# A change to a kernel

A Trainium2 kernel in raw Bass. Each change is traced through the code before it is run; then its result is given, and at the end why.

## The inputs

From the reference program:

~~~python
kernel_name = 'mk_cond_seq_d2_seqx_r4_29cc88'
~~~

The reference program's inputs, by name, type and shape:

~~~text
x: float32 [2, 1024, 288]
cond_1152: float32 [2, 288]
L0_cond_P: float32 [288, 64]
L0_cond_W: float32 [2016, 288]
L0_cond_b: float32 [2016]
L1_cond_qkv_w: float32 [288, 864]
L1_cond_qkv_b: float32 [864]
L1_cond_proj_w: float32 [288, 288]
L1_cond_proj_b: float32 [288]
L1_cond_fc1_w: float32 [288, 1152]
L1_cond_fc1_b: float32 [1152]
L1_cond_fc2_w: float32 [1152, 288]
L1_cond_fc2_b: float32 [288]
L1_cond_ada_w: float32 [288, 1728]
L1_cond_ada_b: float32 [1728]
~~~

## The kernel

This version passes the check below. Parts that the changes do not touch are left out, as marked.

~~~python
from contextlib import ExitStack
import concourse.bass as bass
from concourse import mybir
F32 = mybir.dt.float32
F16 = mybir.dt.float16
ALU = mybir.AluOpType
ACT = mybir.ActivationFunctionType
AX = mybir.AxisListType
B, T, D = 2, 1024, 288
R = 64
H, DH = 16, 18
MLP = 4 * D
P = 128
NT = B * T // P
CH = 512
NCH = B * T // CH
TPC = CH // P
BLK = ((0, 128), (128, 128), (256, 32))
NF = MLP // P
NSKEW = R * (R - 1) // 2
WTILES = 16
WROWS = NSKEW // WTILES
SQUARINGS = 16
FINE = 64.0
EPS = 1e-6
def build(nc, x, c, pmat, wskew, bskew, qkv_w, qkv_b, proj_w, proj_b, fc1_w, fc1_b, fc2_w, fc2_b, ada_w, ada_b, out):
    with ExitStack() as ctx:
        def sb(name, shape, dt=F32):
            return ctx.enter_context(nc.sbuf_tensor(name, shape, dt))
        def sem(name):
            return ctx.enter_context(nc.semaphore(name))
        psum = ctx.enter_context(nc.psum_tensor("psum", [P, 8, 512], F32))
        bank = [psum[:, i, :] for i in range(8)]
        X = sb("X", [P, NT, D])
        big = sb("big", [P, 22528])
        WL = big[0:WROWS, 0:WTILES * D].rearrange("p (t n) -> p t n", t=WTILES)
        o = WTILES * D
        ZT = big[:, 0:T]
        ROT = big[:, T:T + D]
        AD = big[:, T + D:T + 3 * D].rearrange("p (g n) -> p g n", g=2)
        ADA = big[:, o:o + 18 * D].rearrange("p (b n) -> p b n", b=3)
        o += 18 * D
        SWP = big[:, o:o + 3 * D].rearrange("p (b n) -> p b n", b=3)
# ... lines 44 to 46 left out
        SCB = big[0:WROWS, o:o + 2 * D].rearrange("p (b n) -> p b n", b=B)
        o += 6 * D
        SB2 = big[0:1, o:o + D]
        assert o + D <= 22528 - 3 * B * T
        XT = big[:, 22528 - 3 * B * T:22528].rearrange("p (b t) -> p b t", b=3)
        stage = sb("stage", [P, 18 * D])
        SWQ = stage[:, 0:9 * D].rearrange("p (b n) -> p b n", b=3)
        SW2 = stage[:, 9 * D:18 * D].rearrange("p (b n) -> p b n", b=NF)
        JUNK = stage[0:WROWS, 11 * D:15 * D].rearrange("p (a n) -> p a n", a=4)
        WQ = sb("WQ", [P, 5, 3 * D], F16)
        WP = sb("WP", [P, 5, D], F16)
# ... lines 58 to 60 left out
        GATE = sb("GATE", [P, 2, B, D])
        MOD = sb("MOD", [P, 4, 3, B])
        ident = sb("ident", [P, P])
        ones = sb("ones", [P, P])
        scratch = sb("scratch", [P, 9320])
        used = [0]
        def part(rows, *dims):
            n = 1
            for d in dims:
                n *= d
            a = scratch[0:rows, used[0]:used[0] + n]
            used[0] += n
            if len(dims) == 2:
                a = a.rearrange("p (a b) -> p a b", a=dims[0])
            if len(dims) == 3:
                a = a.rearrange("p (a b c) -> p a b c", a=dims[0], b=dims[1])
            return a
        VR = part(WROWS, 2, B, WTILES)
        BR = part(WROWS, WTILES)
        ADAB = part(1, 6 * D)
        SC32 = part(P, 3, 32)
        below = part(R, R)
        lowrow = sb("lowrow", [P, 1])
        TWO = part(P, P)
        II = part(P, P)
        PS = part(P, 3, R)
        PT2 = part(P, D)
        CT = part(P, 3, B)
        SC = part(P, 3, 3, B)
        G = part(R, 2 * R)
        A = part(R, R)
        RI = part(R, R)
        SG = part(R, R)
        RHO = part(R, R)
        ROWS = part(R, 4, R)
        CG = part(R, R)
        CA = part(R, R)
        RA = part(R, R)
        DJ = part(R, 2, R)
        dg = part(R, 8)
        V2 = part(P, R)
        UP = part(R, B, R)
        NEGI = part(R, R)
        XX = part(P, 2 * R)
        YY = part(P, 2, 2 * R)
        T1 = part(P, R)
        NTs = part(P, R)
        ST = sb("ST", [P, 2, 8, NT])
        MV = sb("MV", [P, 2, NT, 2])
        BN = sb("BN", [P, 2, 6])
        FOUR = sb("FOUR", [1, P], F16)
        SELV = sb("SELV", [P, DH], F16)
        MX = sb("MX", [P, NCH, 64])
        MR = sb("MR", [P, NCH, 64], F16)
        RD = sb("RD", [P, 2, 16])
        o = 0
        DX = D + 64
        XN = scratch[:, o:o + 2 * TPC * DX].rearrange("p (a t n) -> p a t n", a=2, t=TPC)
        o += 2 * TPC * DX
        T32 = scratch[:, o:o + 2 * CH].rearrange("p (a n) -> p a n", a=2)
        VG = scratch[:, o:o + 2 * CH].rearrange("p (a g d) -> p a g d", a=2, g=16)
        o += 2 * CH
        OT = [scratch[:, o + a_ * 5 * CH // 2:o + a_ * 5 * CH // 2 + CH] for a_ in range(2)]
        HT = scratch[:, o:o + 5 * CH].bitcast(F16).rearrange("p (a s n) -> p a s n", a=2, s=5)
        o += 5 * CH
        QS = scratch[:, o:o + 4 * CH].bitcast(F16).rearrange("p (a s n) -> p a s n", a=4, s=2)
        assert o + 4 * CH <= 9320
        QKT = [big[:, 14336:22528].bitcast(F16).rearrange("p (w c) -> p w c", w=2),
               big[:, 0:8192].bitcast(F16).rearrange("p (w c) -> p w c", w=2)]
        VT = big[:, 8192:12288].bitcast(F16)
        E = big[:, 12288:12288 + 3 * CH].rearrange("p (a n) -> p a n", a=3)
        CST = big[:, 12288 + 3 * CH:14336].bitcast(F16)
        MASKQ, MASKK = CST[0:8, 0:CH], CST[0:9, CH:2 * CH]
        AO = stage[:, 0:NT * D].rearrange("p (b a e c d) -> p b a e c d", b=B, a=8, e=2, c=8)
        GT = [big[:, 0:NF * CH].bitcast(F16).rearrange("p (s f n) -> p s f n", s=2, f=NF),
              big[:, NF * CH:2 * NF * CH].bitcast(F16).rearrange("p (s f n) -> p s f n", s=2, f=NF)]
        G32 = big[:, 2 * NF * CH:2 * NF * CH + 2 * CH].rearrange("p (a n) -> p a n", a=2)
        YT = big[:, 2 * (NF + 1) * CH:2 * (NF + 1) * CH + 6 * D].rearrange("p (a n) -> p a n", a=6)
        vd = nc.dram_tensor("skew_entries", [B, NSKEW], F32, kind="Internal").ap()
        qkd = nc.dram_tensor("qkv_halves", [2, NCH, 3 * D, CH], F16, kind="Internal").ap()
        in_p, in_c, in_w, in_br, in_ada, in_adab = (sem(n) for n in ("in_p", "in_c", "in_w", "in_br", "in_ada", "in_adab"))
        in_wq, in_wp, in_w1, in_w2 = (sem(n) for n in ("in_wq", "in_wp", "in_w1", "in_w2"))
        in_x = [sem(f"in_x{i}") for i in range(NCH)]
# ... lines 144 to 175 left out
        s_ready, exp_done = sem("s_ready"), sem("exp_done")
        vg_psum, vg_ready, pv_ready, o_sum, o_norm = (sem(n) for n in ("vg_psum", "vg_ready", "pv_ready", "o_sum", "o_norm"))
        proj_ready, proj_mul, x_mid = sem("proj_ready"), sem("proj_mul"), sem("x_mid")
        fc1_ready, gelu_sb, g_high, g_low = sem("fc1_ready"), sem("gelu_sb"), sem("g_high"), sem("g_low")
        fc2_ready, y_mul, y_ready = sem("fc2_ready"), sem("y_mul"), sem("y_ready")
        y_out = [sem(f"y_out{i}") for i in range(6)]
        xn_main = sem("xn_main")
        vg_clear, ot_ready, o_turned = sem("vg_clear"), sem("ot_ready"), sem("o_turned")
        PIV = [bank[0], bank[1]]
        AROW = [bank[2], bank[5]]
        FILL = [bank[3], bank[4]]
        EXPM = bank[6]
        MISC = bank[7]
        SPREAD = [MISC, EXPM]
        work = ["P'", (0, 0), (0, 1), (0, 2), (2, 0), (2, 1), (2, 2), (1, 0), (0, 3), (1, 1), (1, 2), (3, 0), (3, 1), (3, 2),
                "ada 0", "ada 1", (1, 3), "mod"]
        ADA_ROWS = ((0, 1, 3, 4), (2, 5))
        FG = len(work)
        NFILL = FG + 4
        XDONE = [work.index((i + 2, 2)) + 1 for i in range(2)]
        pieces = []
        for n, w in enumerate(work):
            pieces += [(n, p_) for p_ in range({"P'": 2, "mod": 1}.get(w, 4 if w[0] == "a" else 6 if w[1] == 3 else 4))]
        last_piece = {n: i for i, (n, _) in enumerate(pieces)}
        FIRST = 4
        PER = 2
        ROWS_AT = 4
        V_AT = 6
        V_PER = 2
        EXP_AT = 43
        NEXP = 3 + SQUARINGS
        LAG = 2
        assert FIRST + len(pieces) // PER < R + LAG and EXP_AT + NEXP + 2 < R + LAG
        TURN1_AT = 4
        TURN_AT = 2
        def modulated(n):
            return n if n < NCH else n - NCH
        TRB = [bank[0], bank[1]]
        QB = [bank[2], bank[5], bank[6]]
        MXB, SB, VB, PO, OB = [bank[3], bank[4]], [bank[0], bank[1]], bank[2], [bank[5], bank[6]], bank[7]
        FB = [bank[2], bank[3], bank[4]]
        YB = [bank[5], bank[6]]
        PARTS = ((0, 0, P), (1, 1, P), (2, 0, P), (3, 1, P), (0, 2, P), (1, 3, P), (4, 4, 98))
        MT = [(126 * m, min(126, 3 * D - 126 * m)) for m in range(7)]
        NQ = len(MT)
        UNITS = 16 * NCH
        QSCALE = 8.0
        MROW = 16.0
        MASK = (240.0, -60000.0)
        HALVES = 3 * DH
        MROWS = HALVES + 8
        LEAD = 32
        AHEAD = (2, 2, 2, 2, 2, 3, 3)
        assert sum(AHEAD) == 16 and len(AHEAD) == NQ and LEAD == 2 * 16
        NORMS = [(0, TPC * n, TPC) for n in range(NCH)] + [(1, 8 * b, 8) for b in range(B)]
        BEHIND = 2
        def operand(n, w, u, g, rows):
            r = R * (n % 2)
            return QKT[n // 2][r:r + rows, w, 4 * u + g:4 * u + g + 64 * P - 63:64]
        block = ctx.enter_context(nc.Block())
        @block.sync
        def _(sp):
            for b, (r0, n) in enumerate(BLK):
                sp.dma_start(PS[0:n, b, :], pmat[r0:r0 + n, :]).then_inc(in_p, 16)
            sp.wait_ge(ct_clear, 1)
            for b, (r0, n) in enumerate(BLK):
                sp.dma_start(CT[0:n, b, :], c[:, r0:r0 + n].rearrange("b p -> p b"), allow_slow_non_contiguous=True).then_inc(in_c, 16)
            sp.dma_start(WL, wskew.rearrange("(p t) n -> p t n", p=WROWS)).then_inc(in_w, 16)
            for i in (0, 2, 1, 3):
                b, a = divmod(TPC * i, 8)
                sp.dma_start(X[:, TPC * i:TPC * i + TPC, :], x[b].rearrange("(p a) d -> p a d", a=8)[:, a:a + TPC, :]).then_inc(in_x[i], 16)
            sp.dma_start(BR, bskew.rearrange("(p t) -> p t", p=WROWS)).then_inc(in_br, 16)
            def staged(w, bias, dst, s_):
                sp.dma_start(dst[:, 0:2, :], w[0:2 * P, :].rearrange("(b p) n -> p b n", p=P)).then_inc(s_, 16)
                for g in range(3):
                    sp.dma_start(dst[32 * g:32 * g + 32, 2, :], w[2 * P:D, :]).then_inc(s_, 16)
                for g in range(2):
                    sp.dma_start(dst[96 + g:97 + g, 2, :], bias.rearrange("(a n) -> a n", a=1)).then_inc(s_, 16)
            staged(qkv_w, qkv_b, SWQ, in_wq)
            sp.dma_start(ADAB[:, :], ada_b.rearrange("(a n) -> a n", a=1)).then_inc(in_adab, 16)
            for b, (r0, n) in enumerate(BLK):
                sp.dma_start(ADA[0:n, b, :], ada_w[r0:r0 + n, :]).then_inc(in_ada, 16)
            sp.wait_ge(v_all, 1)
            sp.dma_start(vd.rearrange("b (p t) -> p b t", p=WROWS), VR[:, 1]).then_inc(v_out_done, 16)
            sp.wait_ge(v_out_done, 16)
            sp.wait_ge(up_clear, 1)
            for i in range(R - 1):
                at = i * (2 * R - 1 - i) // 2
                sp.dma_start(UP[i:i + 1, :, i + 1:R], vd[:, at:at + R - 1 - i].unsqueeze(0),
                             allow_slow_non_contiguous=True).then_inc(up_in, 16)
            sp.dma_start(SW2, fc2_w.rearrange("(b p) n -> p b n", p=P)).then_inc(in_w2, 16)
            sp.dma_start(SB2[:, :], fc2_b.rearrange("(a n) -> a n", a=1)).then_inc(in_w2, 16)
            staged(proj_w, proj_b, SWP, in_wp)
            staged(fc1_w, fc1_b, SW1, in_w1)
            def halves_out(n):
                for m, (f0, k) in enumerate(MT):
                    idx = NQ * n + m
                    sp.wait_ge(qk_low, idx + 1)
                    sp.dma_start(qkd[:, n, f0:f0 + k, :].rearrange("c f n -> f c n"), QS[0:k, idx % 4, :, :]).then_inc(qk_out[idx % 4], 16)
                for j in range(4):
                    sp.wait_ge(qk_out[j], 16 * len(range(j, NQ * (n + 1), 4)))
            def rows_in(dst, r, n, half, w, s_):
                sp.dma_start(dst[r:r + DH, :].rearrange("p (h c) -> p h c", h=H),
                             qkd[half, n, D * w:D * w + D, :].rearrange("(h d) c -> d h c", h=H)).then_inc(s_, 16)
            def qk_rows(n):
                for w, halves in ((0, (0, 1, 0)), (1, (0, 0, 1))):
                    for c_, half in enumerate(halves):
                        rows_in(QKT[n // 2][:, w, :], R * (n % 2) + DH * c_, n, half, w, qk_in[n])
            def v_rows(n):
                for half in range(2):
                    rows_in(VT, R * (n % 2) + DH * half, n, half, 2, v_in[n])
            def const_rows(n):
                r = R * (n % 2) + HALVES
                for w, k, src in ((0, 8, MASKQ), (1, 9, MASKK)):
                    sp.dma_start(QKT[n // 2][r:r + k, w, :].rearrange("p (h c) -> p h c", h=H),
                                 src.unsqueeze(1).broadcast_to([k, H, CH])).then_inc(att_rows[n // 2], 16)
            def max_row(n):
                sp.wait_ge(mx_half, n + 1)
                r = R * (n % 2) + MROWS
                sp.dma_start(QKT[n // 2][r:r + 1, 0, :].rearrange("p (j u) -> p j u", j=P), MR[:, n, :]).then_inc(max_in[n], 16)
            sp.wait_ge(att_const, 1)
            sp.wait_ge(fill_done, FG)
            const_rows(0)
            const_rows(1)
# ... lines 300 to 326 left out
        def _(pool):
            steps = [0]
            def chain(ins):
                steps[0] += 1
                ins.then_inc(pool_step, 1)
                pool.wait_ge(pool_step, steps[0])
# ... lines 333 to 337 left out
            chain(pool.affine_select(out=below[:, :], in_=below[:, :], compare_op=ALU.is_gt, fill=0.0, base=0,
                                     pattern=[[-1, R]], channel_multiplier=1))
            chain(pool.memset(SC32[:, :, :], 0.0))
            chain(pool.memset(ones[:, :], 1.0))
            pool.tensor_copy(G[:, R:2 * R], ident[0:R, 0:R]).then_inc(consts, 1)
            pool.wait_ge(consts, 1)
# ... lines 344 to 377 left out
            for dst, value, keep in ((MASKQ, MASK[0], ALU.is_equal), (MASKK[0:8], MASK[1], ALU.not_equal)):
                chain(pool.memset(dst, value))
                sel = pool.affine_select(out=dst.rearrange("p (m c) -> p m c", m=8), in_=dst.rearrange("p (m c) -> p m c", m=8),
                                         compare_op=keep, fill=0.0, base=0, pattern=[[-1, 8], [0, 64]], channel_multiplier=1)
                chain(sel) if dst is MASKQ else sel.then_inc(att_const, 1)
            for t in range(NT):
                pool.wait_ge(proj_mul, t + 1)
                pool.tensor_tensor(X[:, t, :], X[:, t, :], YT[:, t % 6, :], ALU.add).then_inc(x_mid, 1)
        @block.tensor
        def _(pe):
            pe.wait_ge(consts, 1)
            pe.wait_ge(in_p, 48)
            for b, (r0, n) in enumerate(BLK):
                mm = pe.matmul(MISC[0:R, 0:R], PS[0:n, b, :], PS[0:n, b, :], start=(b == 0), stop=(b == 2))
            mm.then_inc(gram, 1)
            def filler(n, p_):
                f = FILL[n % 2]
                if p_ == 0 and n >= 2:
                    pe.wait_ge(fill_done, n - 1)
                if work[n] == "P'":
                    for b, (r0, k) in enumerate(BLK):
                        mm = pe.matmul(f[R * p_:R * p_ + R, r0:r0 + k], PS[0:k, b, :], ident[0:k, 0:k], start=True, stop=True)
                elif work[n] == "mod":
                    pe.wait_ge(fill_done, work.index("ada 0") + 1)
                    for b, (r0, k) in enumerate(BLK):
                        mm = pe.transpose(f[0:k, P * b:P * b + P], AD[:, 0, r0:r0 + k], ident[:, :])
                elif work[n][0] == "a":
                    if p_ == 0:
                        pe.wait_ge(in_ada, 48)
                        pe.wait_ge(in_adab, 16)
                        pe.wait_ge(silu, 1)
                    for j, v in enumerate(ADA_ROWS[int(work[n][-1])]):
                        o_, cols = f[32 * j:32 * j + 32, 0:D], slice(D * v, D * v + D)
                        if p_ < 3:
                            k = BLK[p_][1]
                            mm = pe.matmul(o_, SC32[0:k, p_, :], ADA[0:k, p_, cols], start=(p_ == 0), stop=False)
                        else:
                            mm = pe.matmul(o_, ones[0:1, 0:32], ADAB[:, cols], start=False, stop=True)
                elif work[n][1] < 3:
                    i, b = work[n]
                    if b == 0 and p_ == 0:
                        pe.wait_ge(in_x[i], 16)
                    r0, k = BLK[b]
                    mm = pe.transpose(f[0:k, P * p_:P * p_ + P], X[:, TPC * i + p_, r0:r0 + k], ident[:, :])
                else:
                    i = work[n][0]
                    if p_ == 0:
                        pe.wait_ge(fill_done, XDONE[i])
                    half, b = divmod(p_, 3)
                    r0, k = BLK[b]
                    for h in range(2):
                        c0 = CH * (i + 2 * h) + CH // 2 * half
                        mm = pe.matmul(f[R * h:R * h + R, CH // 2 * half:CH // 2 * (half + 1)], PS[0:k, b, :],
                                       XT[0:k, b, c0:c0 + CH // 2], start=(b == 0), stop=(b == 2))
                if pieces[last_piece[n]] == (n, p_):
                    mm.then_inc(fill_ready, 1)
            def gate(n):
                f = MISC
                pe.wait_ge(fill_done, n)
                g, b = divmod(n - FG, 2)
                row = 32 * g + b
                pe.matmul(f[:, 0:D], ident[0:R, row:row + 1].broadcast_to([R, P]), AD[0:R, 1, :], start=True, stop=True).then_inc(fill_ready, 1)
            def skew_matrix():
                pe.wait_ge(consts, 2)
                pe.wait_ge(up_in, 16 * (R - 1))
                for b in range(B):
                    o_ = EXPM[R * b:R * b + R, 0:R]
                    pe.matmul(o_, ident[0:R, 0:R], UP[:, b, :], start=True, stop=False)
                    mm = pe.matmul(o_, UP[:, b, :], NEGI[:, :], start=False, stop=True)
                mm.then_inc(skew_psum, 1)
            def exp_step(n):
                if n == 0:
                    pe.wait_ge(skew_ready, 2)
                pe.wait_ge(exp_sb, n + 1)
                src = YY[:, n % 2, :]
                for h in range(2):
                    cols = slice(R * h, R * h + R)
                    for b in range(B):
                        g = slice(R * b, R * b + R)
                        lhs = (XX if n < 3 else src)[g, R - R * h:2 * R - R * h]
                        mm = pe.matmul(EXPM[g, cols], lhs, src[g, cols], start=True, stop=True)
                mm.then_inc(exp_psum, 1)
            for k in range(R + LAG):
                if k < R:
# ... lines 462 to 464 left out
                    pe.matmul(PIV[k % 2][0:R, k:R + k + 1], ident[0:R, k:k + 1].broadcast_to([R, R]), G[:, k:R + k + 1],
                              start=True, stop=True).then_inc(piv_row, 1)
                own = pieces[max(0, PER * (k - FIRST)):max(0, PER * (k - FIRST + 1))]
                if 0 <= k - EXP_AT - 3 < NEXP:
                    exp_step(k - EXP_AT - 3)
                for n, p_ in own[:1]:
                    filler(n, p_)
                j = k - LAG
                if 0 <= j < R - 1:
                    one = ident[0:R, j:j + 1].broadcast_to([R, R])
                    pe.wait_ge(row_ready, j + 1)
                    pe.matmul(AROW[j % 2][0:R, j:R], one, ROWS[:, j % 4, j:R], start=True, stop=False)
                    pe.wait_ge(a_new, j + 1)
                    pe.matmul(AROW[j % 2][0:R, j:R], NEGI[:, j:j + 1].broadcast_to([R, R]), A[:, j:R], start=False, stop=False)
                    pe.wait_ge(a_sign, j + 1)
                    pe.matmul(AROW[j % 2][0:R, j:R], SG[:, j:j + 1].broadcast_to([R, R]), A[:, j:R],
                              start=False, stop=True).then_inc(a_row, 1)
                for n, p_ in own[1:]:
                    filler(n, p_)
                if k == ROWS_AT:
                    pe.wait_ge(silu, 1)
                    for b in range(B):
                        for kb, (r0, n) in enumerate(BLK):
                            mm = pe.matmul(SPREAD[b][:, r0:r0 + n], SC32[0:n, kb, b:b + 1].broadcast_to([n, P]), ident[0:n, 0:n],
                                           start=True, stop=True)
                        mm.then_inc(row_psum, 1)
                if k == EXP_AT:
# ... lines 492 to 495 left out
            for b in range(B):
                g = slice(R * b, R * b + R)
                mm = pe.matmul(EXPM[g, 0:R], last[g, R:2 * R], V2[g, :], start=True, stop=True)
            mm.then_inc(rot_psum, 1)
            pe.wait_ge(rot_sb, 1)
            for b in range(B):
                g = slice(R * b, R * b + R)
                mm = pe.matmul(MISC[g, 0:R], T1[g, :], V2[g, :], start=True, stop=True)
            mm.then_inc(rot_psum, 1)
            pe.wait_ge(rot_sb, 2)
            for b in range(B):
                g = slice(R * b, R * b + R)
                mm = pe.matmul(PIV[0][g, 0:D], NTs[g, :], PT2[g, :], start=True, stop=True)
            mm.then_inc(rot_psum, 1)
            pe.wait_ge(rot_sb, 3)
            pe.wait_ge(fill_done, FG)
            def delta(t):
                if t >= 2:
                    pe.wait_ge(x_rot, t - 1)
                b, a = divmod(t, 8)
                g = slice(R * b, R * b + R)
                pe.matmul(FILL[t % 2][:, 0:D], ZT[g, P * a:P * a + P], ROT[g, :], start=True, stop=True).then_inc(delta_ready, 1)
            def turn(n):
                attended = NCH <= n < 2 * NCH
                if attended:
                    pe.wait_ge(o_norm, 8 * ((n - NCH) // 2 + 1))
                else:
                    pe.wait_ge(xn_ready, modulated(n) + 1)
                for b, (r0, k) in enumerate(BLK):
                    idx = 3 * n + b
                    if idx >= 2:
                        pe.wait_ge(split_done if NCH <= (idx - 2) // 3 < 2 * NCH else cast_done, idx - 1)
                    f = TRB[idx % 2]
                    for j in range(TPC):
                        cols = slice(P * j, P * j + P)
                        rows = 96 if b == 2 else P
                        if not attended:
                            mm = pe.transpose(f[0:rows, cols], XN[:, n % 2, j, r0:r0 + rows], ident[:, :])
                            continue
                        at = D * (TPC * (n - NCH) + j) + r0
                        if b < 2:
                            mm = pe.transpose(f[:, cols], stage[:, at:at + P], ident[:, :])
                        else:
                            for g in range(3):
                                mm = pe.matmul(f[32 * g:32 * g + 32, cols], stage[:, at:at + 32], ident[:, :], start=True, stop=True)
                    mm.then_inc(tr_ready, 1)
            def maxima(s_):
                n, u = divmod(s_, 16)
                if u == 0:
                    pe.wait_ge(qk_in[n], 96)
# ... lines 546 to 550 left out
                for g in range(4):
                    mm = pe.matmul(MXB[s_ % 2][:, P * g:P * g + P], operand(n, 0, u, g, MROWS), operand(n, 1, u, g, MROWS),
                                   start=True, stop=True)
                mm.then_inc(mx_ready, 1)
            def qkv(n):
# ... lines 556 to 558 left out
                    pe.wait_ge(ht_ones, 2)
                for m, (f0, k) in enumerate(MT):
                    if m == TURN_AT and n + 1 < NCH:
                        turn(n + 1)
                    idx = NQ * n + m
                    if idx >= 3:
                        pe.wait_ge(qk_low, idx - 2)
                    for p_, (a_, w_, r) in enumerate(PARTS):
                        mm = pe.matmul(QB[idx % 3][0:k, :], WQ[0:r, w_, f0:f0 + k], HT[0:r, n % 2, a_, :], start=(p_ == 0), stop=(p_ == 6))
                    mm.then_inc(qk_ready, 1)
                    for s_ in range(AHEAD[m] if n >= 2 else 0):
                        maxima(16 * (n - 2) + sum(AHEAD[:m]) + s_)
                    if m < TPC and n + 2 < NCH:
                        delta(TPC * (n + 2) + m)
                    if n == 0 and m >= NQ - 4:
                        gate(FG + m - (NQ - 4))
            for t in range(TPC + 2):
                delta(t)
            turn(0)
            for t in range(TPC + 2, 2 * TPC):
                delta(t)
            for n in range(NCH):
                qkv(n)
            def scores(s_):
                n, u = divmod(s_, 16)
                if u == 0:
                    pe.wait_ge(max_in[n], 16)
                if s_ >= 2:
                    pe.wait_ge(exp_done, s_ - 1)
                for g in range(4):
                    mm = pe.matmul(SB[s_ % 2][:, P * g:P * g + P], operand(n, 1, u, g, MROWS + 1), operand(n, 0, u, g, MROWS + 1),
                                   start=True, stop=True)
                mm.then_inc(s_ready, 1)
            def v_groups(w):
                n, q = divmod(w, 4)
                r = R * (n % 2)
                if q == 0:
                    pe.wait_ge(v_in[n], 32)
                if w:
                    pe.wait_ge(vg_ready, w)
                for g in range(16):
                    mm = pe.matmul(VB[:, DH * g:DH * g + DH], VT[r:r + 2 * DH, 16 * q + g:16 * q + g + 64 * P - 63:64], SELV[r:r + 2 * DH, :],
                                   start=True, stop=True)
                mm.then_inc(vg_psum, 1)
            def values(s_):
                w, q = divmod(s_, 4)
                pe.wait_ge(exp_done, s_ + 1)
                if q == 0:
                    pe.wait_ge(vg_ready, w + 1)
                    if w >= 2:
                        pe.wait_ge(ot_ready, w - 1)
                for g in range(4):
                    mm = pe.matmul(PO[w % 2][32 * g:32 * g + 32, P * q:P * q + P], VG[:, w % 2, 4 * q + g, :],
                                   E[:, s_ % 3, P * g:P * g + P], start=True, stop=True)
                mm.then_inc(pv_ready, 1)
            def turn_values(w):
                pe.wait_ge(ot_ready, w + 1)
                if w:
                    pe.wait_ge(o_norm, w)
                for q in range(4):
                    mm = pe.transpose(OB[:, P * q:P * q + P], OT[w % 2][:, P * q:P * q + P], ident[:, :])
                mm.then_inc(o_turned, 1)
            pe.wait_ge(cast_done, 3 * NCH)
            pe.wait_ge(qk_low, NQ * NCH)
            v_groups(0)
            for s_ in range(LEAD, UNITS + LEAD + 4):
# ... lines 625 to 629 left out
                if 0 <= st - BEHIND < UNITS:
                    values(st - BEHIND)
                    if st % 4 == 2 and st // 4 + 1 < UNITS // 4:
                        v_groups(st // 4 + 1)
                if st >= 7 and st % 4 == 3:
                    turn_values(st // 4 - 1)
            def project(n):
                pe.wait_ge(split_done, 3 * n + 3)
                if n == NCH:
                    pe.wait_ge(weights, 4)
                for j in range(TPC):
                    t = TPC * (n - NCH) + j
                    if t >= 3:
                        pe.wait_ge(proj_mul, t - 2)
                    for p_, (a_, w_, r) in enumerate(PARTS):
                        mm = pe.matmul(QB[t % 3][:, 0:D], HT[0:r, n % 2, a_, P * j:P * j + P], WP[0:r, w_, :], start=(p_ == 0), stop=(p_ == 6))
                    mm.then_inc(proj_ready, 1)
            turn(NCH)
# ... lines 648 to 652 left out
            def fc1(n):
# ... lines 654 to 656 left out
                for m in range(NF):
                    if m == TURN1_AT and n + 1 < 3 * NCH:
                        turn(n + 1)
                    idx = NF * (n - 2 * NCH) + m
                    if idx >= 3:
                        pe.wait_ge(gelu_sb, idx - 2)
                    for p_, (a_, w_, r) in enumerate(PARTS):
                        mm = pe.matmul(FB[idx % 3], W1[0:r, w_, P * m:P * m + P], HT[0:r, n % 2, a_, :], start=(p_ == 0), stop=(p_ == 6))
                    mm.then_inc(fc1_ready, 1)
            def fc2(n):
# ... lines 667 to 671 left out
                for j in range(TPC):
                    t = TPC * c_ + j
                    if t >= 2:
                        pe.wait_ge(y_mul, t - 1)
                    cols = slice(P * j, P * j + P)
                    for half in range(2):
                        pe.matmul(YB[t % 2][:, 0:D], FOUR[:, :], B2[:, half, :], start=(half == 0), stop=False)
                    for f in range(NF):
                        for a_, w_ in ((0, 0), (1, 0), (0, 1)):
                            mm = pe.matmul(YB[t % 2][:, 0:D], g[:, a_, f, cols], W2[:, w_, f, :], start=False, stop=(f == NF - 1 and w_ == 1))
                    mm.then_inc(fc2_ready, 1)
            for n in range(2 * NCH, 3 * NCH):
                fc1(n)
                if n > 2 * NCH:
                    fc2(n - 1)
            fc2(3 * NCH - 1)
        @block.scalar
        def _(act):
            act.wait_ge(in_c, 48)
            act.activation(SC[:, 0], CT[:, :, :], ACT.Exp, scale=-1.0).then_inc(silu_e, 1)
            def fill_out(n):
                act.wait_ge(fill_ready, n + 1)
                f = FILL[n % 2] if n < FG else MISC
                if n >= FG:
                    g, b = divmod(n - FG, 2)
                    cp = act.mul(GATE[:, g, b, :], f[:, 0:D], 1.0 / (FINE * FINE))
                elif work[n] == "P'":
                    cp = act.copy(PT2[:, :], f[:, 0:D])
                elif work[n] == "mod":
                    act.wait_ge(consts, 2)
                    fv = f[:, 0:3 * P].rearrange("p (m v b) -> p v m b", m=3, v=4)[:, :, :, 0:B]
                    for q in range(2):
                        cp = act.activation(MOD[:, q:4:2, 0:2, :], fv[:, q:4:2, 0:2, :], ACT.Copy, scale=FINE, bias=FINE * q)
                        for rep in range(3):
                            cp = act.activation(MOD[32 * rep:32 * rep + 32, q:4:2, 2, :], fv[0:32, q:4:2, 2, :], ACT.Copy, scale=FINE, bias=FINE * q)
                            if rep < 2 or q == 0:
                                cp.then_inc(mod_part, 1)
                elif work[n][0] == "a":
                    g = int(work[n][-1])
                    rows = 32 * len(ADA_ROWS[g])
                    cp = act.copy(AD[0:rows, g, :], f[0:rows, 0:D])
                else:
                    i, b = work[n]
                    if b < 3:
                        k = BLK[b][1]
                        cp = act.copy(XT[0:k, b, CH * i:CH * i + CH], f[0:k, :])
                    else:
                        act.wait_ge(v_all, 1)
                        cp = act.copy(ZT[:, CH * i:CH * i + CH], f[:, :])
                cp.then_inc(fill_done, 1)
            for k in range(R + LAG + 1):
                if k < R - 1:
# ... lines 724 to 729 left out
                    act.activation(ROWS[:, k % 4, k:R], PIV[k % 2][0:R, k:R], ACT.Copy, scale=RHO[:, k:k + 1]).then_inc(row_ready, 1)
                for n, i in last_piece.items():
                    if FIRST + i // PER == k - 1:
                        fill_out(n)
                if k == ROWS_AT:
                    for b in range(B):
# ... lines 736 to 743 left out
            def norm_root(q):
                l, t0, k = NORMS[q]
                act.wait_ge(stats, q + 1)
                act.activation(ST[:, l, 1, t0:t0 + k], ST[:, l, 0, t0:t0 + k], ACT.Sqrt).then_inc(root2, 1)
            def turn_out(n, l):
                if 2 <= n < NCH:
                    act.wait_ge(qk_ready, NQ * (n - 1))
                elif n < NCH + 2 and l is None:
                    act.wait_ge(o_turned, UNITS // 4)
                elif NCH < n < 2 * NCH + 2:
                    act.wait_ge(proj_ready, TPC * (n - NCH - 1))
                elif n >= 2 * NCH + 2:
                    act.wait_ge(fc1_ready, NF * (n - 2 * NCH - 1))
                for b in range(3):
                    idx = 3 * n + b
                    act.wait_ge(tr_ready, idx + 1)
                    rows = 96 if b == 2 else P
                    batch = (n % NCH) // 2
                    src, high = TRB[idx % 2][0:rows, :], HT[0:rows, n % 2, 4 if b == 2 else b, :]
                    if l == 0:
                        src = src.rearrange("p (a m v) -> p a m v", a=TPC, m=8)
                        high = high.rearrange("p (m a v) -> p a m v", a=TPC, m=8)
                    if l is None:
                        act.mul(high, src, FINE).then_inc(cast_done, 1)
                        continue
                    if idx >= 2:
                        act.wait_ge(split_done, idx - 1)
                    full = T32[0:rows, idx % 2, :]
                    if l == 0:
                        full = full.rearrange("p (m a v) -> p a m v", a=TPC, m=8)
                    for dst, s_ in ((full, t32_ready), (high, cast_done)):
                        act.activation(dst, src, ACT.Identity, scale=MOD[0:rows, 2 * l + 1, b, batch:batch + 1],
                                       bias=MOD[0:rows, 2 * l, b, batch:batch + 1]).then_inc(s_, 1)
            def qkv_out(n):
                for m, (f0, k) in enumerate(MT):
                    if m == TURN_AT and n + 1 < NCH:
                        turn_out(n + 1, 0)
                    idx = NQ * n + m
                    act.wait_ge(qk_ready, idx + 1)
                    if idx >= 4:
                        act.wait_ge(qk_out[idx % 4], 16 * (idx // 4))
                    act.mul(QS[0:k, idx % 4, 0, :], QB[idx % 3][0:k, :], QSCALE / (FINE * FINE)).then_inc(qk_high, 1)
                    if n == 0 and m >= NQ - 4:
                        fill_out(FG + m - (NQ - 4))
            norm_root(0)
            turn_out(0, 0)
            norm_root(1)
            for n in range(NCH):
                qkv_out(n)
                if n + 2 < NCH:
                    norm_root(n + 2)
            def exponentials(s_):
                act.wait_ge(s_ready, s_ + 1)
                if s_ >= 3:
                    act.wait_ge(pv_ready, s_ - 2)
                act.activation(E[:, s_ % 3, :], SB[s_ % 2], ACT.Exp, scale=DH ** -0.5 / (QSCALE * QSCALE)).then_inc(exp_done, 1)
            def v_out(w):
                act.wait_ge(vg_psum, w + 1)
                if w == 0:
                    act.wait_ge(vg_clear, 2)
                if w >= 2:
                    act.wait_ge(pv_ready, 4 * w - 4)
                act.mul(VG[:, w % 2, :, 0:DH], VB[:, 0:16 * DH].rearrange("p (g d) -> p g d", g=16), 1.0 / QSCALE).then_inc(vg_ready, 1)
            def values_out(w):
                act.wait_ge(pv_ready, 4 * w + 4)
                if w >= 2:
                    act.wait_ge(o_turned, w - 1)
                act.copy(OT[w % 2], PO[w % 2]).then_inc(ot_ready, 1)
            v_out(0)
            for st in range(UNITS + 4):
                if st < UNITS:
                    exponentials(st)
                if st >= BEHIND and st % 4 == 2 and st // 4 + 1 < UNITS // 4:
                    v_out(st // 4 + 1)
                if st >= 6 and st % 4 == 2:
                    values_out((st - 6) // 4)
            turn_out(NCH, None)
# ... lines 821 to 826 left out
            def gelu(n):
                for m in range(NF):
                    if m == TURN1_AT and n + 1 < 3 * NCH:
                        turn_out(n + 1, 1)
                    idx = NF * (n - 2 * NCH) + m
                    act.wait_ge(fc1_ready, idx + 1)
                    if idx >= 2:
                        act.wait_ge(g_low, idx - 1)
                    act.activation(G32[:, idx % 2, :], FB[idx % 3], ACT.Gelu, scale=1.0 / (FINE * FINE)).then_inc(gelu_sb, 1)
# ... lines 836 to 838 left out
        def _(dve):
            dve.wait_ge(gram, 1)
            dve.wait_ge(consts, 1)
            dve.tensor_copy(G[:, 0:R], MISC[0:R, 0:R]).then_inc(g_new, 1)
            dve.tensor_copy(A[:, :], PS[0:R, 0, :]).then_inc(a_new, 1)
            dve.wait_ge(g_new, 1)
            dve.wait_ge(a_new, 1)
            def silu_cond():
                dve.wait_ge(silu_e, 1)
                dve.tensor_scalar(SC[:, 1], SC[:, 0], 1.0, None, ALU.add).then_inc(silu_e, 1)
                dve.wait_ge(silu_e, 2)
                dve.reciprocal(SC[:, 2], SC[:, 1]).then_inc(silu_e, 1)
                dve.wait_ge(silu_e, 3)
                dve.tensor_tensor(SC32[:, :, 0:B], SC[:, 2], CT[:, :, :], ALU.mult).then_inc(silu, 1)
            def skew_entries(t):
                if t == 0:
                    dve.wait_ge(in_w, 16)
                    dve.wait_ge(rows_sb, 2)
                for b in range(B):
                    n = B * t + b
                    if n >= 4:
                        dve.wait_ge(v_sum, n - 3)
                    dve.tensor_tensor_reduce(JUNK[:, n % 4, :], WL[:, t, :], SCB[:, b, :], 1.0, 0.0, ALU.mult, ALU.add,
                                             VR[:, 0, b, t:t + 1]).then_inc(v_sum, 1)
            def sign(j):
                dve.scalar_tensor_tensor(out=SG[:, j:j + 1], in0=A[:, j:j + 1], scalar=0.0, in1=TWO[0:R, j:j + 1],
                                         op0=ALU.is_ge, op1=ALU.mult).then_inc(a_sign, 1)
# ... lines 866 to 929 left out
            dve.wait_ge(rot_psum, 2)
            dve.tensor_copy(NTs[:, :], MISC[:, 0:R]).then_inc(rot_sb, 1)
            dve.wait_ge(rot_psum, 3)
            dve.tensor_copy(ROT[:, :], PIV[0][:, 0:D]).then_inc(rot_sb, 1)
            def stat(l, t):
                idx = NT * l + t
                if t >= 2 or l:
                    dve.wait_ge(bn_s, 2 * idx - 2)
                dve.bn_stats(BN[:, t % 2, :], X[:, t, :]).then_inc(bn_s, 1)
                dve.wait_ge(bn_s, 2 * idx + 1)
                dve.bn_aggr(MV[:, l, t, :], BN[:, t % 2, :]).then_inc(bn_s, 1)
# ... lines 941 to 957 left out
            def source(n, l):
                if n >= 2:
                    dve.wait_ge(tr_ready, 3 * n - 3)
                for j in range(TPC):
                    t = TPC * (n % NCH) + j
                    dve.tensor_scalar(XN[:, n % 2, j, 0:D], X[:, t, :], MV[:, l, t, 0:1], ST[:, l, 6, t:t + 1],
                                      ALU.subtract, ALU.mult).then_inc(xn_main, 1)
                dve.wait_ge(xn_main, TPC * (modulated(n) + 1))
                dve.tensor_copy(XN[:, n % 2, :, D:DX].rearrange("p t (a c) -> p t a c", a=2),
                                XN[:, n % 2, :, D - 32:D].unsqueeze(2).broadcast_to([P, TPC, 2, 32])).then_inc(xn_ready, 1)
# ... lines 968 to 980 left out
            def maximum(s_):
                n, u = divmod(s_, 16)
                dve.wait_ge(mx_ready, s_ + 1)
                dve.tensor_reduce(MX[:, n, 4 * u:4 * u + 4], MXB[s_ % 2].rearrange("p (g c) -> p g c", g=4), AX.X, ALU.max,
                                  negate=True).then_inc(mx_used, 1)
                if u == 15:
                    dve.wait_ge(mx_used, s_ + 1)
                    dve.tensor_scalar(MR[:, n, :], MX[:, n, :], 1.0 / MROW, None, ALU.mult).then_inc(mx_half, 1)
            def ones_rows(n):
                for a_ in range(2):
                    dve.memset(HT[96:P, a_, 4, :], FINE).then_inc(ht_ones, 1)
                dve.wait_ge(ht_ones, 2 * n + 2)
            def rotated(t):
                dve.wait_ge(delta_ready, t + 1)
                dve.tensor_tensor(X[:, t, :], FILL[t % 2][:, 0:D], X[:, t, :], ALU.add).then_inc(x_rot, 1)
                if t >= 1:
                    dve.wait_ge(x_rot, t)
                    if t % TPC:
                        stat(0, t - 1)
                if t % TPC == TPC - 1:
                    dve.wait_ge(x_rot, t + 1)
                    stat(0, t)
            for t in range(TPC):
                rotated(t)
            norm_scales(0)
            dve.wait_ge(fill_done, FG)
            source(0, 0)
            for t in range(TPC, TPC + 2):
# ... lines 1009 to 1090 left out
            def result(n):
                for j in range(TPC):
                    t = TPC * (n - 2 * NCH) + j
                    dve.wait_ge(fc2_ready, t + 1)
                    if t >= 6:
                        dve.wait_ge(y_out[t % 6], 16 * (t // 6))
                    dve.tensor_tensor(YT[:, t % 6, :], YB[t % 2][:, 0:D], GATE[:, 1, t // 8, :], ALU.mult).then_inc(y_mul, 1)
                    dve.wait_ge(y_mul, t + 1)
                    dve.tensor_tensor(YT[:, t % 6, :], YT[:, t % 6, :], X[:, t, :], ALU.add).then_inc(y_ready, 1)
# ... lines 1100 to 1106 left out
_INS = ["x", "cond_1152", "L0_cond_P", "L0_cond_W", "L0_cond_b", "L1_cond_qkv_w", "L1_cond_qkv_b", "L1_cond_proj_w",
        "L1_cond_proj_b", "L1_cond_fc1_w", "L1_cond_fc1_b", "L1_cond_fc2_w", "L1_cond_fc2_b", "L1_cond_ada_w", "L1_cond_ada_b"]
def kernel(**inputs):
# ... lines 1110 to 1115 left out
    for name in _INS:
        a = _np.ascontiguousarray(inputs[name])
        arrays[f"in_{name}_dram"] = a
        args.append(nc.dram_tensor(f"in_{name}_dram", a.shape, _mybir.dt.from_np(a.dtype), kind="ExternalInput").ap())
    args.append(nc.dram_tensor("out_0_dram", (2, 1024, 288), _mybir.dt.float32, kind="ExternalOutput").ap())
# ... lines 1121 to 1124 left out
~~~

## The check

Each version is built for the chip and then run in the instruction-level simulator with its race detector on. The run must end, and the outputs must be finite and agree with the reference within bounds. A version can fail by a data race, a semaphore race, a deadlock, NaN or inf, wrong values, a read of memory that it has not written, or a refusal by the build. The simulator fills memory that was never written with NaN and refuses most reads of bytes that still belong to an earlier tile. The race detector takes semaphore waits and drains, with what follows from them, as order. Queue order serves between TensorE's matmuls and transposes, except in the row-tile case below; on another engine it does not order a compute instruction's write after an earlier compute instruction's read, whatever the distance. It also counts as data races, when nothing orders them, two engines on one PSUM bank and 32-partition quadrant, reads included; two matmuls from different row tiles of one tiling mode into one bank and quadrant; and two Pool instructions in which different Q7 cores both read or both write the same 16 partitions, the cores being counted from each operand's start partition. A wait on an engine's compute instruction covers its earlier compute instructions. Most reads of SBUF or PSUM bytes last written under another tensor's name are refused, padding included.

## Change 1, to the kernel above

~~~diff
--- before.py
+++ after.py
@@ -188,13 +188,14 @@
         MISC = bank[7]
         SPREAD = [MISC, EXPM]
         work = ["P'", (0, 0), (0, 1), (0, 2), (2, 0), (2, 1), (2, 2), (1, 0), (0, 3), (1, 1), (1, 2), (3, 0), (3, 1), (3, 2),
-                "ada 0", "ada 1", (1, 3), "mod"]
+                "ada 0", (1, 3), "mod"]
         ADA_ROWS = ((0, 1, 3, 4), (2, 5))
         FG = len(work)
-        NFILL = FG + 4
+        work.append("ada 1")
+        NFILL = FG + 5
         XDONE = [work.index((i + 2, 2)) + 1 for i in range(2)]
         pieces = []
-        for n, w in enumerate(work):
+        for n, w in enumerate(work[:FG]):
             pieces += [(n, p_) for p_ in range({"P'": 2, "mod": 1}.get(w, 4 if w[0] == "a" else 6 if w[1] == 3 else 4))]
         last_piece = {n: i for i, (n, _) in enumerate(pieces)}
         FIRST = 4
@@ -391,7 +392,7 @@
                 mm = pe.matmul(MISC[0:R, 0:R], PS[0:n, b, :], PS[0:n, b, :], start=(b == 0), stop=(b == 2))
             mm.then_inc(gram, 1)
             def filler(n, p_):
-                f = FILL[n % 2]
+                f = FILL[n % 2] if n < FG else MISC
                 if p_ == 0 and n >= 2:
                     pe.wait_ge(fill_done, n - 1)
                 if work[n] == "P'":
@@ -429,12 +430,12 @@
                         c0 = CH * (i + 2 * h) + CH // 2 * half
                         mm = pe.matmul(f[R * h:R * h + R, CH // 2 * half:CH // 2 * (half + 1)], PS[0:k, b, :],
                                        XT[0:k, b, c0:c0 + CH // 2], start=(b == 0), stop=(b == 2))
-                if pieces[last_piece[n]] == (n, p_):
+                if (n, p_) == (FG, 3) or n < FG and pieces[last_piece[n]] == (n, p_):
                     mm.then_inc(fill_ready, 1)
             def gate(n):
                 f = MISC
                 pe.wait_ge(fill_done, n)
-                g, b = divmod(n - FG, 2)
+                g, b = divmod(n - FG - 1, 2)
                 row = 32 * g + b
                 pe.matmul(f[:, 0:D], ident[0:R, row:row + 1].broadcast_to([R, P]), AD[0:R, 1, :], start=True, stop=True).then_inc(fill_ready, 1)
             def skew_matrix():
@@ -571,9 +572,11 @@
                     if m < TPC and n + 2 < NCH:
                         delta(TPC * (n + 2) + m)
                     if n == 0 and m >= NQ - 4:
-                        gate(FG + m - (NQ - 4))
+                        gate(FG + 1 + m - (NQ - 4))
             for t in range(TPC + 2):
                 delta(t)
+            for p_ in range(4):
+                filler(FG, p_)
             turn(0)
             for t in range(TPC + 2, 2 * TPC):
                 delta(t)
@@ -692,8 +695,8 @@
             def fill_out(n):
                 act.wait_ge(fill_ready, n + 1)
                 f = FILL[n % 2] if n < FG else MISC
-                if n >= FG:
-                    g, b = divmod(n - FG, 2)
+                if n > FG:
+                    g, b = divmod(n - FG - 1, 2)
                     cp = act.mul(GATE[:, g, b, :], f[:, 0:D], 1.0 / (FINE * FINE))
                 elif work[n] == "P'":
                     cp = act.copy(PT2[:, :], f[:, 0:D])
@@ -784,9 +787,10 @@
                         act.wait_ge(qk_out[idx % 4], 16 * (idx // 4))
                     act.mul(QS[0:k, idx % 4, 0, :], QB[idx % 3][0:k, :], QSCALE / (FINE * FINE)).then_inc(qk_high, 1)
                     if n == 0 and m >= NQ - 4:
-                        fill_out(FG + m - (NQ - 4))
+                        fill_out(FG + 1 + m - (NQ - 4))
             norm_root(0)
             turn_out(0, 0)
+            fill_out(FG)
             norm_root(1)
             for n in range(NCH):
                 qkv_out(n)
~~~

### Trace

1. The hunks, in order.
 - The work list drops "ada 1" from the ring. FG goes from 18 to 17, "ada 1" is appended as entry 17, and NFILL becomes 22. `pieces` covers entries 0 to 16 only.
 - `filler` picks MISC for n ≥ FG.
 - The increment of fill_ready also fires at (FG, 3).
 - `gate` indexes by n - FG - 1, and its callers pass FG + 1 + ....
 - PE runs `filler(FG, 0..3)` after delta(0..5) and before turn(0). It reads SC32, ADA, ones and ADAB and writes MISC.
 - `fill_out` treats n > FG as gates. ACT runs `fill_out(FG)` after turn_out(0, 0), reading MISC and writing AD[:, 1].

2. Ring counts. The pieces are 2 for "P'", 12 × 4 = 48 for the transposes, 2 × 6 = 12 for the (i, 3) entries, 4 for "ada 0" and 1 for "mod", 67 in all. The assertion FIRST + 67 // 2 = 37 < 66 holds. "ada 0" is entry 14, (1, 3) is 15 and "mod" is 16. "mod" waits fill_done ≥ 16 - 1 = 15, and `work.index("ada 0") + 1` is also 15, so AD[:, 0] is written by then. XDONE is [7, 14]; entry 15 with i = 1 waits for 14, which entries 0 to 13 supply. No stall appears in the ring.

3. Does the late group deadlock? PE in `filler(17, 0)` waits fill_done ≥ 16, in_ada ≥ 48, in_adab ≥ 16 and silu ≥ 1. All come from work earlier than this point. It increments fill_ready to 18 before turn(0). ACT's turn_out(0, 0) needs tr_ready from turn(0), which needs xn_ready from DVE `source(0, 0)`, which needs fill_done ≥ FG = 17, met by the ring. ACT then waits fill_ready ≥ 18, already posted, and raises fill_done to 18. Gate 18 waits fill_done ≥ 18, with g, b = divmod(0, 2) = (0, 0). Gates 19 to 21 follow with (0, 1), (1, 0), (1, 1). No cycle shows.

4. Is MISC free? Its previous use is the rotation product, read by `dve.tensor_copy(NTs[:, :], MISC[:, 0:R]).then_inc(rot_sb, 1)`. PE waits rot_sb ≥ 2 and then ≥ 3 before the deltas. Gate 18 overwrites MISC only after fill_done ≥ 18, the ACT read's own increment. "ada 1" has two rows, so partitions 0 to 63 are written and `rows = 64` are read. Each quadrant has its own start at p_ = 0 and accumulates alone in the bank. This bank is closed by those waits.

5. The operands now live longer. Who overwrites them? ADA is big columns 4608 to 9792. QKT[1] (0 to 8192) and VT (8192 on) alias it, but const_rows(0) and const_rows(1) go to QKT[0] at 14336 on. The later row loads are partly left out and are not guessed at. AD[:, 1] is big 1600 to 1888, clear of ZT (0 to 1024) and ROT (1024 to 1312).

6. ADAB and SC32 lie in `scratch`. The parts are laid out as VR with 2 × 2 × 16 = 64 columns at 0, BR with 16 at 64, ADAB with 6 × 288 = 1728 at 80 to 1808, and SC32 with 96 at 1808 to 1904. XN begins at scratch 0 with DX = 352, so XN[:, 0] is columns 0 to 1408 and XN[:, 1] is 1408 to 2816.

7. The new group's last pieces are `pe.matmul(o_, ones[0:1, 0:32], ADAB[:, cols], ...)` for v = 2 and v = 5. For v = 2 the columns are 80 + 576 = 656 to 944 of partition 0. For v = 5 they are 80 + 1440 = 1520 to 1808. XN[:, 0, 1, 0:288] covers scratch 352 to 640, its padding 640 to 704, and XN[:, 0, 2] covers 704 to 1056. So the v = 2 bias row lies under XN[:, 0].

8. Is the write of XN[:, 0] ordered after that read? The writer is DVE `source(0, 0)`. Before it stand rotated(0..3), norm_scales(0) and `dve.wait_ge(fill_done, FG)`. In the earlier code FG was 18 and counted "ada 1", so ACT's evacuation proved the ADAB reads finished. Now the wait is for 17, which stops at "mod". For n = 0 `source` has no tr_ready wait. rotated(3) needs delta_ready ≥ 4, and PE posts that before delta(4), delta(5) and the filler. Hence nothing there covers the filler.

9. Is the reverse order possible, with the read after the write? PE's last DVE wait before the filler is delta(5)'s `x_rot ≥ 4`. That is rotated(3), which DVE issues before source(0, 0). The filler's fill_done wait of 16 comes from ACT entries that do not depend on XN. The wait on xn_ready is inside turn(0), after the filler. Neither direction is ordered.

10. Could the left-out norm_scales close it? It would have to wait for fill_ready or fill_done ≥ 18, or an equivalent. fill_done 18 comes only after ACT's turn_out(0, 0), which itself needs source(0, 0); such a wait would hang. fill_ready 18 is the one possible edge, and the diff leaves norm_scales untouched while fill_ready is consumed by ACT in every printed place. ACT's norm_root(0), ahead of turn_out, waits only on stats, so a root2 wait gives no edge to the filler.

11. The other reads are SC32 at 1808 to 1904 and ADAB v = 5 at 1520 to 1808, both under XN[:, 1]. That buffer is written by source(1, 0), whose place among DVE's left-out lines cannot be fixed. For n = 1 the printed `source` has no tr_ready wait either. This adds risk, but step 8 already suffices.

12. Weighing. Bank use, gate numbering and fill counts hold. The fault is ADAB's v = 2 row, read by PE while DVE writes XN[:, 0] over it, with no semaphore between them in either direction. The race is independent of timing. Wrong gate values could follow if DVE wins, but the unordered pair would be reported first. The forecast is a data race in SBUF scratch.

Verdict before the run: it fails with a data race (chance of passing: 4 in 100).

### Result

The version failed with a data race.

~~~text
RaceCondition: Single-core race (core 0)
WRITE(scratch) without proper synchronization with prior op READ(scratch) which is PE instruction #458, but this WRITE is only synchronized with PE instructions through #449.
Prior Instruction I-1298 :  PE Matmult out=[dt.float32@psum_set+3584:[[4096, 32], [1, 288]]] in=[dt.float32@scratch_set+656:[[9320, 1], [1, 288]], dt.float32@ones_set:[[128, 1], [1, 32]]] start_tensor_calc=False stop_tensor_calc=True tile_size=(32, 32) tile_position=(0, 0) 
Current Instruction I-6184 : DVE TensorScalarPtr out=[dt.float32@scratch_set+704:[[9320, 128], [1, 288]]] in=[dt.float32@X_set+576:[[4608, 128], [1, 288]], dt.float32@MV_set+4:[[64, 128], [1, 1]], dt.float32@ST_set+98:[[256, 128], [1, 1]]] op0=AluOpType.subtract reverse0=False op1=AluOpType.mult reverse1=False apply_transpose=False is_tensor_scalar_addr=False is_scalar_tensor_tensor=False is_tensor_tensor_scan=False negate_second_output=False  update:S[xn_main]++1
~~~

## Trying a fix

Step 8 found this fault. PE #458 is its v = 2 bias matmul: ADAB at scratch 656 to 944. DVE's write at 704 is `source(0, 0)` for j = 2. Its coverage through #449 is delta(3); delta(4) and delta(5) are #450 and #451, and the filler starts at #452.

~~~diff
--- before.py
+++ after.py
@@ -574,8 +574,8 @@
                     if n == 0 and m >= NQ - 4:
                         gate(FG + 1 + m - (NQ - 4))
+            for p_ in range(4):
+                filler(FG, p_)
             for t in range(TPC + 2):
                 delta(t)
-            for p_ in range(4):
-                filler(FG, p_)
             turn(0)
             for t in range(TPC + 2, 2 * TPC):
~~~

With the filler ahead of delta(0), rotated(3)'s wait for delta_ready 4 covers its ADAB and SC32 reads before any XN write. MISC is already free through rot_sb 3, and the filler's own waits are met by then. No count changes: fill_done 18 is still ACT's late copy, and "ada 1" stays outside the ring. The remaining risk is a left-out line that relied on FG counting "ada 1", which the first race may have hidden. Chance of passing: 88 in 100.

The patched version passed the check.

The run confirms the new order: `rotated(3)`'s wait for `delta_ready` ≥ 4 now covers all eight filler matmuls before `source(0, 0)`. The patched version was not run on a chip. The patch cures the fault and keeps "ada 1" outside the ring. The filler now comes ahead of the first rotation; by the same wait of `rotated(3)`, a place just ahead of delta(3) should also do, though that version was not run. The forecast's remaining risk was a guess at left-out lines.

## Why change 1 failed

The rule is the check's own: a write needs a semaphore wait or drain ordering it after another engine's earlier read. Before the change, `dve.wait_ge(fill_done, FG)` at 18 counted ACT's evacuation of "ada 1", which proved PE's reads finished. The Trainium skill's page "Trainium Architecture — The Big Picture" calls unsynchronised concurrent access by independent engines to one memory a real hazard, so a chip is exposed too; whether DVE would win there was not tried.

The trace in hindsight. The forecast was right. Steps 7 and 8 decided it, and both hold. The result settles step 10's doubt: the left-out norm_scales supplies no edge. Step 11's risk, SC32 and the v = 5 row under `XN[:, 1]`, rested on the left-out placement of `source(1, 0)` and was never reported. In the patched version those reads come before delta(0), so any write that DVE issues after `rotated(3)` is ordered after them as well.

To carry over. When a group of instructions is moved past a counted wait, list every operand it reads, work out which later buffers alias those columns, and check that the lowered count, or another wait, still covers the moved reads.
